# A change to a kernel

A Trainium2 kernel in raw Bass. Each change is traced through the code before it is run; then its result is given, and at the end why.

## The inputs

From the reference program:

~~~python
kernel_name = 'mk_macaron_d1_jaxref_r8_70c780'
~~~

The reference program's inputs, by name, type and shape:

~~~text
L0_attn_x: float32 [4, 1024, 128]
L0_attn_Wq: float32 [128, 128]
L0_attn_bq: float32 [128]
L0_attn_Wk: float32 [128, 128]
L0_attn_bk: float32 [128]
L0_attn_Wv: float32 [128, 128]
L0_attn_bv: float32 [128]
L0_attn_Wp: float32 [128, 128]
L0_attn_bp: float32 [128]
L0_ffn_wqkv: float32 [2, 128, 1536]
L0_ffn_q_scale: float32 [2, 64]
L0_ffn_k_scale: float32 [2, 64]
L0_ffn_wo: float32 [2, 512, 128]
L0_ffn_ln_g: float32 [2, 128]
L0_ffn_ln_b: float32 [2, 128]
L0_ffn_w1: float32 [2, 128, 682]
L0_ffn_b1: float32 [2, 682]
L0_ffn_w2: float32 [2, 341, 128]
L0_ffn_b2: float32 [2, 128]
~~~

## The kernel

This version passes the check below. Parts that the changes do not touch are left out, as marked.

~~~python
from contextlib import ExitStack
import numpy as np
import concourse.bass as bass
from concourse import mybir
FP32 = mybir.dt.float32
BF16 = mybir.dt.bfloat16
ALU = mybir.AluOpType
ACT = mybir.ActivationFunctionType
AX = mybir.AxisListType
P = 128
B, T, C = 4, 1024, 128
NT = T // P
LAYERS = 2
FH, FD, WIN = 8, 64, 64
PAIRS = FH // 2
INNER = FH * FD
HID = int(C * 4 * 2 / 3)
CH = 3
HC = -(-HID // CH)
QK_SCALE = 8.0
H, DH = 16, 8
QUADS = H // 4
PARTS = 3
KROWS = PARTS * PARTS * DH
UNITS = 64
LEAD = UNITS - 8
# ... lines 27 to 33 stand in the diff
    half = np.arange(0, FD, 2, dtype=np.float32)
    inv = (np.float32(1.0) / np.float32(10000.0) ** (half / np.float32(FD))).astype(np.float32)
    t = np.arange(T, dtype=np.float32)
    freqs = (t[:, None] * inv[None, :]).astype(np.float32)
    freqs = np.concatenate([freqs, freqs], axis=-1)
    base = ((half + np.float32(0.4 * FD)) / np.float32(1.4 * FD)).astype(np.float32)
    power = ((t - T // 2) / np.float32(WIN // 2)).astype(np.float32)
    scale = (base[None, :].astype(np.float64) ** power[:, None]).astype(np.float32)
    scale = np.concatenate([scale, scale], axis=-1)
    cos, sin = np.cos(freqs), np.sin(freqs)
    sign = np.concatenate([-np.ones(FD // 2), np.ones(FD // 2)]).astype(np.float32)
    out = np.empty((2, T, 2, FD), np.float32)
    out[0, :, 0] = cos * scale * np.float32(QK_SCALE)
    out[1, :, 0] = sin * scale * sign * np.float32(QK_SCALE)
    out[0, :, 1] = cos / scale
    out[1, :, 1] = sin / scale * sign
    return np.ascontiguousarray(out.reshape(2, NT, P, 2, FD).transpose(0, 2, 1, 3, 4))
C_ID, C_CENTRE, C_MASK_Q = 0, P, 2 * P
C_MASK_K = C_MASK_Q + 4 * P
C_END = C_MASK_K + 2 * WIN
def constants():
    c = np.zeros((P, C_END), np.float32)
    c[:, C_ID:C_ID + P] = np.eye(P)
    c[:, C_CENTRE:C_CENTRE + P] = np.eye(P) - 1.0 / P
    i, j = np.arange(WIN)[:, None], np.arange(WIN)[None]
    causal, back = j <= i, i <= j
    rows = np.empty((2, 2, WIN, P), np.float32)
    for later in range(2):
        rows[later, 0] = np.concatenate([np.where(back & bool(later), 0, MASKED), np.where(causal, 0, MASKED)], axis=1)
        rows[later, 1] = np.concatenate([np.where(back, 0, MASKED), np.where(causal, 0, MASKED)], axis=1)
    for head in range(2):
        c[head * WIN:(head + 1) * WIN, C_MASK_Q:C_MASK_K] = rows.transpose(2, 0, 1, 3).reshape(WIN, 4 * P)
    for k, mask in enumerate((rows[0, 0], rows[1, 0])):
        c[:, C_MASK_K + k * WIN:C_MASK_K + (k + 1) * WIN] = mask.T
    return c
class Memory:
    def __init__(self):
        self.used_semaphores = []
def semaphore(nc, m, ctx, name):
    handle = ctx.enter_context(nc.semaphore(name))
    m.used_semaphores.append(handle)
    return handle
def clear_semaphores(nc, m):
    numbers = sorted(handle.num for handle in m.used_semaphores)
    while numbers:
        run = 1
        while run < len(numbers) and numbers[run] == numbers[0] + run:
            run += 1
        nc.sync.sem_clear(range(numbers[0], numbers[0] + run))
        del numbers[:run]
    m.used_semaphores.clear()
    nc.all_engine_barrier()
class LayerNorm:
    def __init__(self, nc, m, ctx, name, dst):
        self.nc, self.m, self.dst = nc, m, dst
        self.sq, self.log_var, self.rstd = (
            ctx.enter_context(nc.sbuf_tensor(f"{name}_{n}", [P, 2, 512], FP32)) for n in ("sq", "log_var", "rstd"))
        self.centred, self.squared, self.varred, self.logged, self.rstd_ready, self.normed = (
            semaphore(nc, m, ctx, f"{name}_{n}")
            for n in ("centred", "squared", "varred", "logged", "rstd_ready", "normed"))
    def tensor(self, pe):
        nc, m, N = self.nc, self.m, B * T // 512
        for n in range(N + 1):
            if n < N:
# ... lines 98 to 108 left out
    def scalar(self, act):
        nc, m, N = self.nc, self.m, B * T // 512
        nc.scalar.preload_act_table_set("natural_log_exp_and_others")
        for n in range(N + 1):
            if n < N:
# ... lines 114 to 127 left out
    def vector(self, dve):
        nc, m, N = self.nc, self.m, B * T // 512
        for n in range(N):
# ... lines 131 to 146 left out
def setup_phase(nc, m, a, dst, binary, small_in, aw_in):
    ctx = ExitStack()
    with ctx:
        def sb(name, shape, dt=FP32):
            return ctx.enter_context(nc.sbuf_tensor(name, shape, dt))
        def sem(name):
            return semaphore(nc, m, ctx, name)
# ... lines 154 to 160 left out
        zeroed = sem("su_zeroed")
        x_in = sem("su_x_in")
        c_in = sem("su_c_in")
        w_in = sem("su_w_in")
        qkv_in = sem("su_qkv_in")
        t_in = sem("su_t_in")
        binary_out = sem("su_binary_out")
        summed, signs, scaled, turned, weights = (sem(f"su_{s}") for s in ("summed", "signs", "scaled", "turned", "weights"))
# ... lines 169 to 171 left out
        ready = sem("su_ready")
        x_tr = sem("su_x_tr")
        x_ev = sem("su_x_ev")
        bias_mm = sem("su_bias_mm")
        bias_done = sem("su_bias_done")
        tables = sem("su_tables")
# ... lines 178 to 183 left out
        def _(sp):
# ... lines 185 to 188 left out
            sp.wait_ge(zeroed, 1)
# ... lines 190 to 205 left out
        def _(pool):
# ... lines 207 to 210 left out
            nc.gpsimd.memset(m.mean_ones[:, :], 1.0 / C).then_inc(zeroed, 1)
            for i, name in enumerate(("Wq", "Wk", "Wv", "Wp")):
                pool.dma_start(w[:, i, :], a["L0_attn_" + name]).then_inc(aw_in, 16)
            pool.wait_ge(zeroed, 1)
# ... lines 215 to 235 left out
        def _(dve):
# ... lines 237 to 247 left out
            nc.vector.tensor_reduce(total[:, :], w[:, :, :], AX.X, ALU.add, apply_absolute_value=True)
            nc.vector.tensor_scalar(positive[:, :, :], w[:, :, :], 0.0, None, ALU.is_gt).then_inc(summed, 1)
            dve.wait_ge(summed, 1)
            nc.vector.scalar_tensor_tensor(neg_sign[:, :, :], w[:, :, :], 0.0, positive[:, :, :],
                                           ALU.is_lt, ALU.subtract).then_inc(signs, 1)
# ... lines 253 to 268 left out
            nc.vector.tensor_tensor(m.b1_all[:, :, :], m.bank[7][0:HC, 0:LAYERS * 2 * CH].rearrange("p (l k) -> p l k", l=LAYERS),
                                    b1_raw[:, :, :], ALU.add)
# ... lines 271 to 275 left out
        def _(pe):
# ... lines 277 to 286 left out
            pe.wait_ge(zeroed, 1)
# ... lines 288 to 300 left out
def ffn_phase(nc, m, name):
    ctx = ExitStack()
    with ctx:
        def sb(n, shape, dt=FP32):
            return ctx.enter_context(nc.sbuf_tensor(f"{name}_{n}", shape, dt))
        def sem(n):
            return semaphore(nc, m, ctx, f"{name}_{n}")
# ... lines 308 to 330 left out
        zeroed, ht_staged, x1_zero, x1_before = (
            sem(s) for s in ("zeroed", "ht_staged", "x1_zero", "x1_before"))
        kprev_done, vprev_done, vmix_done = ([sem(f"{s}{b}") for b in range(B)]
# ... lines 334 to 340 left out
        (qk_ready, v_ready, sq_ready, ss_ready, ssc_ready, rn_log, rn_ready,
         rot_done, add_done, qkn_ready, tr_ready, qk_evicted, rounded,
         v_evicted, s_ready, max_ready, d_ready, st_ready, p_ready,
         pv_ready, rd_ready, o_ready, ot_ready, ot_evicted) = [sem(s) for s in per_b]
        (wo_ready, x1_done, h2_staged, cen_ready, csq_ready, var_ready,
         lv_ready, rstd_ready, hn_ready, w2_ready, out_done) = [sem(s) for s in per_it]
        a_ready, g_ready, gelu_done, u_ready = sem("a_ready"), sem("g_ready"), sem("gelu_done"), sem("u_ready")
# ... lines 348 to 373 left out
        def turns(engine, turn, before_layer=None):
# ... lines 375 to 546 left out
        def _(act):
# ... lines 548 to 557 left out
            def values(n, b):
                if isinstance(n.it, int):
                    act.wait_ge(zeroed, 1)
# ... lines 561 to 572 left out
            def evict_qk(n, b):
                if isinstance(n.it, int):
                    act.wait_ge(zeroed, 2)
# ... lines 576 to 652 left out
        def _(dve):
# ... lines 654 to 677 left out
            def sums(n, b):
                nc.vector.tensor_reduce(ss[:, b, :], sq[b % 2][:, :].rearrange("p (h d) -> p h d", d=FD),
                                        AX.X, ALU.add).then_inc(ss_ready, 1)
# ... lines 681 to 710 left out
            def add_attention(f):
# ... lines 712 to 717 left out
                nc.vector.tensor_tensor(x1[:, :, 1:P + 1], G_BANK[:, :].rearrange("p (b t) -> p b t", b=B),
                                        x_in, ALU.add).then_inc(x1_done, 1)
# ... lines 720 to 725 left out
            def gate(f, k, alone=False):
                dve.wait_ge(a_ready, f.chunk(k))
                dve.wait_ge(gelu_done, f.chunk(k))
                nc.vector.scalar_tensor_tensor(u[:, k, :], ag_banks(k, alone)[0][0:HC, :], m.b1_all[:, f.l, k:k + 1], u[:, k, :],
                                               ALU.add, ALU.mult).then_inc(u_ready, 1)
            def add_gated(f):
# ... lines 732 to 734 left out
                nc.vector.scalar_tensor_tensor(x_out, G_BANK[:, :].rearrange("p (b t) -> p b t", b=B), m.b2_all[:, f.l:f.l + 1],
                                               x1[:, :, 1:P + 1], ALU.add, ALU.add).then_inc(out_done, 1)
                if f.l == LAYERS - 1:
# ... lines 738 to 740 left out
                    nc.vector.scalar_tensor_tensor(x, x_out, 0.5, x, ALU.mult, ALU.add)
# ... lines 742 to 793 left out
        def _(pool):
# ... lines 795 to 799 left out
            last.then_inc(zeroed, 1)
            for b in range(B):
                last = nc.gpsimd.memset(q_pad[b][:, :, :, :, :], 0.0)
            last.then_inc(zeroed, 1)
            def add(n, b):
                pool.wait_ge(rot_done, n.cur(b))
                nc.gpsimd.tensor_tensor(rot[b][:, :], rot[b][:, :], rot2[b % 2][:, :], ALU.add).then_inc(add_done, 1)
            def spread(n, b):
                pool.wait_ge(max_ready, n.cur(b))
                nc.gpsimd.tensor_tensor(diag[b % 2][:, :, :, :],
                                        neg_max[:, b, :].rearrange("p (j w) -> p w j", w=2).unsqueeze(3).broadcast_to([P, 2, PAIRS, P]),
                                        m.ident[:, :].unsqueeze(1).unsqueeze(1).broadcast_to([P, 2, PAIRS, P]),
                                        ALU.mult).then_inc(d_ready, 1)
            def turn(n, f, x):
                if n:
                    add(n, 2)
                    spread(n, 0)
                    spread(n, 1)
                    add(n, 3)
                if x:
                    add(x, 0)
                if n:
                    spread(n, 2)
                    spread(n, 3)
                if x:
                    add(x, 1)
            turns(pool, turn)
        @block.sync
        def _(sp):
            def stage(n):
                if not isinstance(n.it, int):
                    sp.lower_val(n.it + 1)
                    sp.wait_ge(zeroed, 1)
                sp.wait_ge(v_ready, n.prev(B - 1))
                sp.wait_ge(out_done, n.it + 1)
                for half in range(2):
                    rows = slice(64 * half, 64 * half + 64)
                    sp.dma_start(hT[rows, :, :], m.xs[rows, bass.ds(n.l, 1), :, bass.ds(n.t * P + (1 - half), P)]
                                 .rearrange("p a b t -> p (a b) t")).then_inc(ht_staged, 16)
            def keep(n, b):
                if isinstance(n.it, int):
                    sp.wait_ge(zeroed, 1)
                sp.wait_ge(st_ready, n.prev(b))
                sp.dma_start(k_blk[b][:, :, 0, :], k_blk[b][:, :, 2, :]).then_inc(kprev_done[b], 16)
                sp.wait_ge(pv_ready, n.prev(b))
                sp.dma_start(v_mix[b][0:64, :, :], v_cur[b][64:128, :, :]).then_inc(vprev_done[b], 16)
            def mix(n, b):
                sp.wait_ge(v_evicted, n.cur(b))
                sp.dma_start(v_mix[b][64:128, :, :], v_cur[b][0:64, :, :]).then_inc(vmix_done[b], 16)
            def turn(n, f, x):
                if n:
                    mix(n, 2)
                    mix(n, 3)
                if x:
                    stage(x)
                    keep(x, 0)
                    keep(x, 1)
                    mix(x, 0)
                    mix(x, 1)
# ... lines 859 to 865 stand in the diff
        else:
            v = scratch[which, bass.ds(b, 1), :, :, bass.ds(j * 4, 4), :]
        return v.rearrange("a i d h t -> (a i d) (h t)")
    sp.dma_start(Q[0:KROWS, :, :].rearrange("p h t -> p (h t)"),
                 quad(0).unsqueeze(0).broadcast_to([PARTS, PARTS * DH, 4 * T])).then_inc(done, 16)
    for i in range(PARTS):
# ... lines 872 to 877 stand in the diff
        return v[:, 0:2, :, at, :].rearrange("a i d h t -> (a i d) (h t)")
    for h in range(4):
        group = slice(32 * h, 32 * h + 32)
        sp.dma_start(Qm[group, :], head(0, h).unsqueeze(0).broadcast_to([2, 2 * DH, T])).then_inc(done, 16)
        for i in range(2):
            half = slice(32 * h + 16 * i, 32 * h + 16 * i + 16)
            sp.dma_start(Km[half, :], head(1, h)[i * DH:(i + 1) * DH].unsqueeze(0).broadcast_to([2, DH, T])).then_inc(done, 16)
def project_phase(nc, m, a, stream, V, Y, Q, K, Qm, Km, scratch, binary):
    N = B * T // 512
    ctx = ExitStack()
    with ctx:
        def sb(n, shape, dt=FP32):
            return ctx.enter_context(nc.sbuf_tensor(f"prj_{n}", shape, dt))
        def sem(n):
# ... lines 892 to 899 stand in the diff
            sem(s) for s in ("centred", "squared", "varred", "logged", "rstd_ready", "normed"))
        qk_ready, part1, rest_ready, part2, part3, v_ready, v_done = (
            sem(s) for s in ("qk_ready", "part1", "rest_ready", "part2", "part3", "v_ready", "v_done"))
        stored = [[sem(f"stored{b}{i}") for i in range(2)] for b in range(B)]
        third_stored = [[sem(f"third_stored{b}{i}") for i in range(2)] for b in range(B)]
        stacks, zeroed = sem("stacks"), sem("zeroed")
# ... lines 906 to 914 stand in the diff
                if n < N:
                    if n >= 2:
                        pe.wait_ge(normed, n - 1)
                    nc.tensor.matmul(cen_bank[n % 2][:, :], m.centre[:, :], m.X[:, n * 512:(n + 1) * 512],
                                     start=True, stop=True).then_inc(centred, 1)
                if 1 <= n <= N:
                    k = n - 1
                    pe.wait_ge(squared, k + 1)
                    if k >= 2:
                        pe.wait_ge(logged, k - 1)
                    nc.tensor.matmul(var_bank[k % 2][:, :], m.mean_ones[:, :], sq[:, k % 2, :],
                                     start=True, stop=True).then_inc(varred, 1)
                if n == 2:
                    pe.wait_ge(loaded, 16 * 5)
                if n >= 2:
                    k = n - 2
                    pe.wait_ge(normed, k + 1)
                    for u in (2 * k, 2 * k + 1):
                        if u >= 3:
                            pe.wait_ge(rest_ready, u - 2)
                        nc.tensor.matmul(qk_bank[u % 3][:, :], m.att_w[:, u % 2, :], stream(k),
                                         start=True, stop=True).then_inc(qk_ready, 1)
                    if k >= 1:
                        pe.wait_ge(v_done, k)
                    for i in range(4):
                        last = nc.tensor.matmul(v_bank[:, i * P:(i + 1) * P], stream(k)[:, i * P:(i + 1) * P],
                                                m.att_w[:, 2, :], start=True, stop=True)
                    last.then_inc(v_ready, 1)
        @block.scalar
        def _(act):
            nc.scalar.preload_act_table_set("natural_log_exp_and_others")
            for n in range(N + 2):
                if n < N:
                    act.wait_ge(centred, n + 1)
                    if n >= 2:
                        act.wait_ge(varred, n - 1)
                    nc.scalar.activation(sq[:, n % 2, :], cen_bank[n % 2][:, :], ACT.Square).then_inc(squared, 1)
                if 1 <= n <= N:
                    k = n - 1
                    act.wait_ge(varred, k + 1)
                    nc.scalar.activation(log_var[:, k % 2, :], var_bank[k % 2][:, :], ACT.Ln,
                                         bias=m.eps[:, :]).then_inc(logged, 1)
                    act.wait_ge(logged, k + 1)
                    if k >= 2:
                        act.wait_ge(normed, k - 1)
                    nc.scalar.activation(rstd[:, k % 2, :], log_var[:, k % 2, :], ACT.Exp,
                                         scale=-0.5).then_inc(rstd_ready, 1)
                if n == 2:
                    act.wait_ge(loaded, 16 * 5)
# ... lines 964 to 977 stand in the diff
                    dve.wait_ge(rstd_ready, k + 1)
                    nc.vector.tensor_tensor(stream(k), cen_bank[k % 2][:, :], rstd[:, k % 2, :], ALU.mult).then_inc(normed, 1)
                if n == 2:
                    dve.wait_ge(loaded, 16 * 5)
                if n >= 2:
                    k = n - 2
                    for u in (2 * k, 2 * k + 1):
                        dve.wait_ge(part1, u + 1)
# ... lines 986 to 1033 stand in the diff
        def sb(n, shape, dt=FP32):
            return ctx.enter_context(nc.sbuf_tensor(f"att_{n}", shape, dt))
        def sem(n):
            return semaphore(nc, m, ctx, f"att_{n}")
        vq = [sb(f"vq{s}", [P, NT, 4, DH + 1]) for s in range(SLOTS)]
        Qm, Km = Qm + [sb("Qm2", [P, T], BF16)], Km + [sb("Km2", [P, T], BF16)]
        probs = [sb(f"probs{r}", [P, 4, 512]) for r in range(2)]
        neg_half = sb("neg_half", [P, SLOTS, 32, 2])
        neg_max = sb("neg_max", [P, 2, 16])
        m_rows = sb("m_rows", [16, 2, P], BF16)
        o_sb = m.xs[:, 1, 2, 1:1025].rearrange("p (k n) -> p k n", k=2)
        rden = sb("rden", [P, 2, 4, 4])
        (set_up, ring_filled, ring_freed, combined, slot_free, rows_in, e_filled, e_done, av_done,
# ... lines 1047 to 1053 stand in the diff
        def e_slot(e):
            return m.psum[:, 3 + 2 * e:5 + 2 * e, :]
        def ring_uses(ahead, first):
            uses = [[] for _ in range(STEPS)]
            for u in range(UNITS):
                k = LEAD + u
                if ahead or k < UNITS:
                    uses[u // 4].append(("max", k // UNITS, k % UNITS))
                    if k in (UNITS + 1, UNITS + UNITS // 2 + 1):
                        uses[u // 4].append(("rows", 0, 1) if k == UNITS + 1 else ("rows", 1, 0))
            if not ahead:
                uses[UNITS // 4 - LEAD // 4].append(("rows", 0, 1))
            if not first:
                uses[2].append(("out", -1, 1))
            uses[10].append(("out", 0, 0))
            return uses
        USES = UNITS + 4
        BEFORE = LEAD + 1
        first_uses = [("max", 0, u) for u in range(LEAD)]
        first_uses.insert(UNITS // 2 + 2, ("rows", 0, 0))
        class Quad:
            def __init__(self, i, c):
                self.i, self.c = i, c
                self.n = i * SLOTS + c
# ... lines 1078 to 1085 stand in the diff
                return ring[(self.used + local) % 3]
            def step(self, u):
                return self.i * (SLOTS * STEPS) + (self.c * STEPS + u + 1)
            def pairs(self, u, e):
                return self.i * (SLOTS * STEPS * 2) + ((self.c * STEPS + u) * 2 + e + 1)
            def rows(self, qc, ahead=0):
                return self.i * (SLOTS * 2) + ((self.c + ahead) * 2 + qc + 1)
            def half(self, qc, ahead=0):
                return self.i * (SLOTS * 2) + ((self.c + ahead) * 2 + qc + 1)
        def body(engine, turn):
            turn(Quad(0, 0), True, False)
            rounds = (B * QUADS - 2) // SLOTS
            with engine.Fori(0, rounds) as i:
                for c in range(SLOTS):
                    turn(Quad(i, c + 1), True, True)
            for n in range(rounds * SLOTS + 1, B * QUADS):
                turn(Quad((n - 1) // SLOTS, (n - 1) % SLOTS + 1), n < B * QUADS - 1, True)
        @block.tensor
        def _(pe):
            def fill(use, q, bank, freed):
                if freed is not None:
                    pe.wait_ge(ring_freed, freed)
                if use[0] == "max":
# ... lines 1109 to 1115 stand in the diff
                elif use[0] == "rows":
                    _, ahead, qc = use
                    pe.wait_ge(combined, q.rows(qc, ahead))
                    last = nc.tensor.transpose(bank[0:16, 0:P], neg_max[:, qc, :], m.ident[:, :])
                else:
                    _, ahead, qc = use
                    pe.wait_ge(o_evicted, q.half(qc, ahead) + 1)
                    for i in range(4):
                        last = nc.tensor.transpose(bank[:, i * P:(i + 1) * P], o_sb[:, qc, i * P:(i + 1) * P], m.ident[:, :])
                last.then_inc(ring_filled, 1)
            pe.wait_ge(set_up, 1)
            start = Quad(0, 0)
            for k, use in enumerate(first_uses):
                fill(use, start, ring[k % 3], k - 2 if k >= 3 else None)
            def scores(q, u, e):
                qc, kt = u // NT, u % NT
                pe.wait_ge(e_done, q.pairs(u, e))
                for h in (2 * e, 2 * e + 1):
                    last = nc.tensor.matmul(e_slot(e)[:, h % 2, :], K[q.slot()][:, h, kt * P:(kt + 1) * P],
                                            Q[q.slot()][:, h, qc * 512:(qc + 1) * 512], start=True, stop=True)
                last.then_inc(e_filled, 1)
            def products(q, u, ahead=0):
                qc, kt = u // NT, u % NT
                if kt == 0:
                    pe.wait_ge(o_evicted, q.half(qc, ahead))
                pe.wait_ge(e_done, q.pairs(u + ahead * STEPS, 1) + 2)
                for h in range(4):
                    last = nc.tensor.matmul(O[32 * h:32 * h + DH + 1, :], vq[q.slot(ahead)][:, kt, h, :], probs[u % 2][:, h, :],
                                            start=kt == 0, stop=kt == NT - 1)
                last.then_inc(av_done, 1)
# ... lines 1146 to 1151 stand in the diff
                    scores(q, u, 0)
                    scores(q, u, 1)
                    for k, use in enumerate(uses + [None] * (4 - len(uses))):
                        if k == 2 and u:
                            products(q, u - 1)
                        elif k == 2 and later:
                            products(q, STEPS - 1, -1)
                        if use:
                            fill(use, q, q.bank(local), q.ring(local) - 3)
                            local += 1
                if not more:
                    products(q, STEPS - 1)
                    fill(("out", 0, 1), q, q.bank(local), q.ring(local) - 3)
            body(pe, turn)
        @block.scalar
        def _(act):
            def evict(q, qc, ahead=0):
                act.wait_ge(av_done, q.step(NT * qc + NT - 1 + ahead * STEPS) + 2)
                act.wait_ge(rd_ready, q.half(qc, ahead))
                nc.scalar.activation(o_sb[:, qc, :], O[:, :], ACT.Copy).then_inc(o_evicted, 1)
            def turn(q, more, later):
                for u in range(STEPS):
                    for e in range(2):
                        act.wait_ge(e_filled, q.pairs(u, e))
                        if e == 0:
                            act.wait_ge(av_done, q.step(u))
                        nc.scalar.activation(probs[u % 2][:, 2 * e:2 * e + 2, :], e_slot(e), ACT.Exp,
                                             scale=float(DH) ** -0.5).then_inc(e_done, 1)
                    if u == 0 and later:
                        evict(q, 1, -1)
                    if u == NT:
                        evict(q, 0)
                if not more:
                    evict(q, 1)
            act.sem_inc(e_done, 2)
            act.sem_inc(av_done, 2)
            act.sem_inc(rd_ready, 2)
            act.sem_inc(o_evicted, 1)
            body(act, turn)
        @block.vector
        def _(dve):
            def drain(use, q, bank, filled):
                dve.wait_ge(ring_filled, filled)
                if use[0] == "max":
                    _, ahead, u = use
                    h, qt, kc = u % 4, u // 8, u // 4 % 2
                    row = qt // 4 * 16 + h * 4 + qt % 4
                    last = nc.vector.tensor_reduce(neg_half[:, q.slot(ahead), row, kc:kc + 1], bank[:, :], AX.X, ALU.max, negate=True)
                elif use[0] == "rows":
                    last = nc.vector.tensor_copy(m_rows[:, use[2], :], bank[0:16, 0:P])
                else:
                    _, ahead, qc = use
                    out = bank[:, :].rearrange("p (i g r) -> p i g r", i=4, g=4)
                    nc.vector.reciprocal(rden[:, qc, :, :], out[:, :, :, DH]).then_inc(rd_ready, 1)
                    dve.wait_ge(rd_ready, q.half(qc, ahead) + 2)
                    b, j = (q.n + ahead) // QUADS, (q.n + ahead) % QUADS
# ... lines 1208 to 1210 left out
            def combine(q, use, uses_done):
                what, ahead, u = use
                if what != "max" or u % (UNITS // 2) != UNITS // 2 - 1:
                    return
                qc = u // (UNITS // 2)
                dve.wait_ge(ring_freed, uses_done)
                nc.vector.tensor_tensor(neg_max[:, qc, :], neg_half[:, q.slot(ahead), 16 * qc:16 * qc + 16, 0],
                                        neg_half[:, q.slot(ahead), 16 * qc:16 * qc + 16, 1], ALU.min).then_inc(combined, 1)
            def stage(q, ahead):
                k = q.n + ahead
                src = V[:, bass.ds(k // QUADS * NT, NT), bass.ds(k % QUADS * 32, 32)].rearrange("p t (h d) -> p t h d", h=4)
                nc.vector.tensor_copy(vq[q.slot(ahead)][:, :, :, 0:DH], src).then_inc(v_staged, 1)
            start = Quad(0, 0)
            for s in range(SLOTS):
                nc.vector.memset(vq[s][:, :, :, :], 1.0)
            nc.vector.memset(O[:, :], 0.0).then_inc(set_up, 1)
            dve.wait_ge(set_up, 1)
            stage(start, 0)
            for k, use in enumerate(first_uses):
                drain(use, start, ring[k % 3], k + 1)
                combine(start, use, k + 1)
            def turn(q, more, later):
                local = 0
                for u, uses in enumerate(ring_uses(more, not later)):
                    for use in uses:
                        drain(use, q, q.bank(local), q.ring(local))
                        combine(q, use, q.ring(local))
                        local += 1
                    if u == 3 and more:
                        stage(q, 1)
                if not more:
                    drain(("out", 0, 1), q, q.bank(local), q.ring(local))
            body(dve, turn)
        @block.sync
        def _(sp):
            def rows(q, ahead, qc, written):
                sp.wait_ge(ring_freed, written)
                for h in range(4):
                    row = Q[q.slot(ahead)][KROWS:KROWS + 1, h, qc * 512:(qc + 1) * 512]
                    sp.dma_start(row.rearrange("a (t q) -> a t q", t=4), m_rows[4 * h:4 * h + 4, qc, :]).then_inc(rows_in, 16)
            rows(Quad(0, 0), 0, 0, UNITS // 2 + 3)
            def turn(q, more, later):
                order = [use for step in ring_uses(more, not later) for use in step]
                rows(q, 0, 1, q.ring(order.index(("rows", 0, 1))))
                if more:
                    rows(q, 1, 0, q.ring(order.index(("rows", 1, 0))))
            body(sp, turn)
        @block.gpsimd
        def _(pool):
            def turn(q, more, later):
                order = [use for step in ring_uses(more, not later) for use in step]
                quads_left = not isinstance(q.n, int) or q.n < B * QUADS - 2
                if quads_left and later:
                    pool.wait_ge(ring_freed, q.ring(order.index(("out", -1, 1))))
# ... lines 1265 to 1273 stand in the diff
    ctx = ExitStack()
    with ctx:
        def sem(n):
            return semaphore(nc, m, ctx, f"outp_{n}")
        yT = ctx.enter_context(nc.sbuf_tensor("outp_yT", [P, 2, 512], FP32))
        turned, evicted, projected, added = (sem(s) for s in ("turned", "evicted", "projected", "added"))
        block = ctx.enter_context(nc.Block())
        @block.tensor
        def _(pe):
            for n in range(N + 1):
                if n < N:
                    if n >= 2:
                        pe.wait_ge(evicted, n - 1)
                    for i in range(4):
                        last = nc.tensor.transpose(m.bank[n % 2][:, i * P:(i + 1) * P], Y[:, 4 * n + i, :], m.ident[:, :])
                    last.then_inc(turned, 1)
                if n >= 1:
                    k = n - 1
                    pe.wait_ge(evicted, k + 1)
                    if k >= 2:
                        pe.wait_ge(added, k - 1)
                    nc.tensor.matmul(m.bank[2 + k % 2][:, :], m.att_w[:, 3, :], yT[:, k % 2, :],
                                     start=True, stop=True).then_inc(projected, 1)
        @block.scalar
        def _(act):
            for n in range(N):
                act.wait_ge(turned, n + 1)
                if n >= 2:
                    act.wait_ge(projected, n - 1)
                nc.scalar.activation(yT[:, n % 2, :], m.bank[n % 2][:, :], ACT.Copy).then_inc(evicted, 1)
        @block.vector
        def _(dve):
            for n in range(N):
                x = m.X[:, n * 512:(n + 1) * 512]
                dve.wait_ge(projected, n + 1)
                nc.vector.scalar_tensor_tensor(x, m.bank[2 + n % 2][:, :], m.att_bias[:, 2:3], x,
                                               ALU.add, ALU.add).then_inc(added, 1)
def store_phase(nc, m, a):
    ctx = ExitStack()
    with ctx:
        rows = ctx.enter_context(nc.sbuf_tensor("st_rows", [P, B * NT, C], FP32))
        back = semaphore(nc, m, ctx, "st_back")
        evicted = semaphore(nc, m, ctx, "st_evicted")
        stored = semaphore(nc, m, ctx, "st_stored")
        block = ctx.enter_context(nc.Block())
        N = B * NT // 4
        @block.tensor
        def _(pe):
            for n in range(N):
                if n >= 4:
                    pe.wait_ge(evicted, n - 3)
                for i in range(4):
                    last = nc.tensor.transpose(m.bank[n % 4][:, i * P:(i + 1) * P], m.X[:, (4 * n + i) * P:(4 * n + i + 1) * P], m.ident[:, :])
                last.then_inc(back, 1)
        @block.vector
        def _(dve):
            for n in range(N):
# ... lines 1331 to 1333 left out
        def _(sp):
            for b in range(B):
                sp.wait_ge(evicted, (b + 1) * NT // 4)
                sp.dma_start(a["out"][b].rearrange("(t p) c -> p t c", p=P), rows[:, b * NT:(b + 1) * NT, :]).then_inc(stored, 16)
            sp.wait_ge(stored, 16 * B)
def build(nc, a):
    ctx = ExitStack()
    with ctx:
        m = Memory()
        def sb(name, shape, dt=FP32):
            return ctx.enter_context(nc.sbuf_tensor(name, shape, dt))
# ... lines 1345 to 1347 left out
        m.X = sb("X", [P, B * T])
        m.xs = sb("xs", [P, 2, B, T + 1])
# ... lines 1350 to 1363 left out
        scratch = nc.dram_tensor("qk_parts", (2, B, PARTS, DH, H, T), BF16, kind="Internal").ap()
# ... lines 1365 to 1371 left out
        with ExitStack() as branch:
            m.att_w, m.att_bias, m.bv_row, V, Y = (
                branch.enter_context(nc.sbuf_tensor(name, shape, FP32)) for name, shape in (
                    ("att_w", [P, 4, C]), ("att_bias", [P, 3]), ("bv_row", [P, C]),
                    ("V", [P, B * NT, C]), ("Y", [P, B * NT, C])))
            Q, K = ([branch.enter_context(nc.sbuf_tensor(f"{name}{s}", [ROWS, 4, T], BF16)) for s in range(SLOTS)]
                    for name in ("Q", "K"))
            Qm, Km = ([branch.enter_context(nc.sbuf_tensor(f"{name}{s}", [P, T], BF16)) for s in range(2)]
                      for name in ("Qm", "Km"))
            project_phase(nc, m, a, stream, V, Y, Q, K, Qm, Km, scratch, binary)
            clear_semaphores(nc, m)
            attention_phase(nc, m, a, V, Y, Q, K, Qm, Km, scratch)
# ... lines 1384 to 1396 left out
def kernel(**inputs):
# ... lines 1398 to 1400 left out
    arrays = {name: np.ascontiguousarray(inputs[name]) for name in INPUTS}
# ... lines 1402 to 1404 left out
    a["out"] = nc.dram_tensor("out", (B, T, C), FP32, kind="ExternalOutput").ap()
# ... lines 1406 to 1408 left out
~~~

## The check

Each version is built for the chip and then run in the instruction-level simulator with its race detector on. The run must end, and the outputs must be finite and agree with the reference within bounds. A version can fail by a data race, a semaphore race, a deadlock, NaN or inf, wrong values, a read of memory that it has not written, or a refusal by the build. The simulator fills memory that was never written with NaN and refuses most reads of bytes that still belong to an earlier tile. The race detector takes semaphore waits and drains, with what follows from them, as order. Queue order serves between TensorE's matmuls and transposes, except in the row-tile case below; on another engine it does not order a compute instruction's write after an earlier compute instruction's read, whatever the distance. It also counts as data races, when nothing orders them, two engines on one PSUM bank and 32-partition quadrant, reads included; two matmuls from different row tiles of one tiling mode into one bank and quadrant; and two Pool instructions in which different Q7 cores both read or both write the same 16 partitions, the cores being counted from each operand's start partition. A wait on an engine's compute instruction covers its earlier compute instructions. Most reads of SBUF or PSUM bytes last written under another tensor's name are refused, padding included.

## Change 1, to the kernel above

~~~diff
--- before.py
+++ after.py
@@ -27,7 +27,9 @@
 STEPS = 16
 SLOTS = 3
 ROWS = 96
-LOADS = 1 + PARTS + 12
+LOADS = 1 + PARTS
+M_LOADS = 12
+ONES_BF16 = float(np.array([0x3F803F80], np.uint32).view(np.float32)[0])
 MROWS = 4 * DH
 MASKED = -1e30
 def rotary_tables():
@@ -859,7 +861,7 @@
                     keep(x, 2)
                     keep(x, 3)
             turns(sp, turn)
-def load_stacks(sp, a, scratch, Q, K, Qm, Km, b, j, done):
+def load_stacks(sp, scratch, Q, K, b, j, done):
     def quad(which):
         if isinstance(b, int):
             v = scratch[which, b:b + 1, :, :, 4 * j:4 * j + 4, :]
@@ -872,6 +874,7 @@
         rows = slice(i * PARTS * DH, (i + 1) * PARTS * DH)
         sp.dma_start(K[rows, :, :].rearrange("p h t -> p (h t)"),
                      quad(1)[i * DH:(i + 1) * DH].unsqueeze(0).broadcast_to([PARTS, DH, 4 * T])).then_inc(done, 16)
+def load_max_stacks(sp, scratch, Qm, Km, b, j, done):
     def head(which, h):
         v = scratch[which, b:b + 1] if isinstance(b, int) else scratch[which, bass.ds(b, 1)]
         at = slice(4 * j + h, 4 * j + h + 1) if isinstance(b, int) else bass.ds(j * 4 + h, 1)
@@ -892,8 +895,11 @@
             return semaphore(nc, m, ctx, f"prj_{n}")
         passing = Y[:, :, :].rearrange("p t c -> p (t c)")
         sq, log_var, rstd = (passing[:, i * 1024:(i + 1) * 1024].rearrange("p (k n) -> p k n", k=2) for i in range(3))
-        SLOT = 8
-        parts = sb("parts", [P, SLOT, PARTS, 512], BF16)
+        SLOT = 4
+        parts = sb("parts", [P, SLOT, PARTS, T], BF16)
+        def part(u, i):
+            n = u // 2
+            return parts[:, (2 * (n // 2) + u % 2) % SLOT, i, (n % 2) * 512:(n % 2 + 1) * 512]
         rest = m.xs[:, 1, 0, 1:1025].rearrange("p (k n) -> p k n", k=2)
         loaded = sem("loaded")
         centred, squared, varred, logged, rstd_ready, normed = (
@@ -906,9 +912,8 @@
         ctx.enter_context(nc.allow_non_contiguous_dma(reason="a few columns of parameters"))
         block = ctx.enter_context(nc.Block())
         cen_bank, var_bank, qk_bank, v_bank = m.bank[0:2], m.bank[2:4], m.bank[4:7], m.bank[7]
-        def part_rows(u, i):
-            n = u // 2
-            return scratch[u % 2, n // 2, i, :, :, (n % 2) * 512:(n % 2 + 1) * 512].rearrange("d h t -> h d t")
+        def part_rows(which, b, i):
+            return scratch[which, b, i, :, :, :].rearrange("d h t -> h d t")
         @block.tensor
         def _(pe):
             for n in range(N + 2):
@@ -964,14 +969,14 @@
                 if n >= 2:
                     for u in (2 * n - 4, 2 * n - 3):
                         act.wait_ge(qk_ready, u + 1)
-                        if u >= SLOT:
-                            act.wait_ge(stored[(u - SLOT) // 4][u % 2], 16 * 2 * 2)
-                            act.wait_ge(third_stored[(u - SLOT) // 4][u % 2], 16 * 2)
-                        nc.scalar.activation(parts[:, u % SLOT, 0, :], qk_bank[u % 3][:, :], ACT.Identity,
+                        if u // 4 >= 2:
+                            act.wait_ge(stored[u // 4 - 2][u % 2], 16 * 2)
+                            act.wait_ge(third_stored[u // 4 - 2][u % 2], 16)
+                        nc.scalar.activation(part(u, 0), qk_bank[u % 3][:, :], ACT.Identity,
                                              bias=m.att_bias[:, u % 2:u % 2 + 1]).then_inc(part1, 1)
         @block.vector
         def _(dve):
-            nc.vector.memset(K[1][64:ROWS, :, :], 1.0).then_inc(zeroed, 1)
+            nc.vector.memset(K[1][64:ROWS, :, :].rearrange("p h t -> p (h t)").bitcast(FP32), ONES_BF16)
             for n in range(1, N + 2):
                 if n <= N:
                     k = n - 1
@@ -986,48 +991,44 @@
                         if u >= 2:
                             dve.wait_ge(part3, u - 1)
                         nc.vector.scalar_tensor_tensor(rest[:, u % 2, :], qk_bank[u % 3][:, :], m.att_bias[:, u % 2:u % 2 + 1],
-                                                       parts[:, u % SLOT, 0, :], ALU.add, ALU.subtract).then_inc(rest_ready, 1)
+                                                       part(u, 0), ALU.add, ALU.subtract).then_inc(rest_ready, 1)
                         dve.wait_ge(rest_ready, u + 1)
-                        nc.vector.tensor_copy(parts[:, u % SLOT, 1, :], rest[:, u % 2, :]).then_inc(part2, 1)
+                        nc.vector.tensor_copy(part(u, 1), rest[:, u % 2, :]).then_inc(part2, 1)
                     dve.wait_ge(v_ready, k + 1)
                     nc.vector.tensor_tensor(V[:, 4 * k:4 * k + 4, :], v_bank[:, :].rearrange("p (i o) -> p i o", i=4),
                                             m.bv_row[:, :].unsqueeze(1).broadcast_to([P, 4, C]), ALU.add).then_inc(v_done, 1)
         @block.gpsimd
         def _(pool):
-            nc.gpsimd.memset(Q[0][64:ROWS, :, :], 0.0)
-            nc.gpsimd.memset(K[0][64:ROWS, :, :], 1.0)
-            nc.gpsimd.memset(Q[1][64:ROWS, :, :], 0.0).then_inc(zeroed, 1)
-            pool.wait_ge(zeroed, 2)
+            for tile, value in ((Q[0], 0.0), (K[0], ONES_BF16), (Q[1], 0.0), (Q[2], 0.0), (K[2], ONES_BF16)):
+                nc.gpsimd.memset(tile[64:ROWS, :, :].rearrange("p h t -> p (h t)").bitcast(FP32), value).then_inc(zeroed, 1)
+            pool.wait_ge(zeroed, 5)
             for u in range(2 * N):
                 pool.wait_ge(part2, u + 1)
-                nc.gpsimd.tensor_tensor(parts[:, u % SLOT, 2, :], rest[:, u % 2, :], parts[:, u % SLOT, 1, :],
-                                        ALU.subtract).then_inc(part3, 1)
-                pool.wait_ge(part3, u + 1)
-                pool.dma_start(part_rows(u, 2), parts[:, u % SLOT, 2, :]).then_inc(third_stored[u // 4][u % 2], 16)
-            nc.gpsimd.memset(Q[2][64:ROWS, :, :], 0.0)
-            nc.gpsimd.memset(K[2][64:ROWS, :, :], 1.0)
+                nc.gpsimd.tensor_tensor(part(u, 2), rest[:, u % 2, :], part(u, 1), ALU.subtract).then_inc(part3, 1)
+                if u % 4 >= 2:
+                    pool.wait_ge(part3, u + 1)
+                    pool.dma_start(part_rows(u % 2, u // 4, 2), parts[:, (2 * (u // 4) + u % 2) % SLOT, 2, :]).then_inc(third_stored[u // 4][u % 2], 16)
         @block.sync
         def _(sp):
             sp.dma_start(m.att_w[:, :, :], binary).then_inc(loaded, 16)
             for i, name in enumerate(("bq", "bk", "bp")):
                 sp.dma_start(m.att_bias[:, i:i + 1], a["L0_attn_" + name].rearrange("(p a) -> p a", a=1)).then_inc(loaded, 16)
             sp.dma_start(m.bv_row[:, :], a["L0_attn_bv"].rearrange("(a n) -> a n", a=1).broadcast_to([P, C])).then_inc(loaded, 16)
-            for u in range(2 * N):
-                n = u // 2
-                for i in range(2):
-                    sp.wait_ge((part1, part2)[i], u + 1)
-                    sp.dma_start(part_rows(u, i), parts[:, u % SLOT, i, :]).then_inc(stored[n // 2][u % 2], 16)
-                if u == 5:
-                    sp.wait_ge(zeroed, 2)
+            for b in range(B):
+                for which in range(2):
+                    u = 4 * b + 2 + which
+                    for i in range(2):
+                        sp.wait_ge((part1, part2)[i], u + 1)
+                        sp.dma_start(part_rows(which, b, i), parts[:, (2 * b + which) % SLOT, i, :]).then_inc(stored[b][which], 16)
+                if b == 1:
                     for which in range(2):
-                        sp.wait_ge(stored[0][which], 16 * 2 * 2)
-                        sp.wait_ge(third_stored[0][which], 16 * 2)
-                    load_stacks(sp, a, scratch, Q[0], K[0], Qm[0], Km[0], 0, 0, stacks)
-            for b in range(1, B):
+                        sp.wait_ge(stored[0][which], 16 * 2)
+                    load_max_stacks(sp, scratch, Qm[0], Km[0], 0, 0, stacks)
+            for b in range(B):
                 for which in range(2):
-                    sp.wait_ge(stored[b][which], 16 * 2 * 2)
-                    sp.wait_ge(third_stored[b][which], 16 * 2)
-            sp.wait_ge(stacks, 16 * LOADS)
+                    sp.wait_ge(stored[b][which], 16 * 2)
+                    sp.wait_ge(third_stored[b][which], 16)
+            sp.wait_ge(stacks, 16 * M_LOADS)
 def attention_phase(nc, m, a, V, Y, Q, K, Qm, Km, scratch):
     ctx = ExitStack()
     with ctx:
@@ -1047,7 +1048,7 @@
          o_evicted, rd_ready, v_staged) = (sem(s) for s in (
              "set_up", "ring_filled", "ring_freed", "combined", "slot_free", "rows_in", "e_filled",
              "e_done", "av_done", "o_evicted", "rd_ready", "v_staged"))
-        stack_in = [sem(f"stack_in{s}") for s in range(SLOTS)]
+        stack_in, max_in = ([sem(f"{name}{s}") for s in range(SLOTS)] for name in ("stack_in", "max_in"))
         block = ctx.enter_context(nc.Block())
         ring = m.bank[0:3]
         O = m.bank[7]
@@ -1078,8 +1079,10 @@
                 self.used = BEFORE + c * USES - (1 if c else 0)
             def slot(self, ahead=0):
                 return (self.c + ahead) % SLOTS
-            def stack(self, ahead):
-                return (self.i + ((self.c + ahead) // SLOTS + (self.slot(ahead) != 0))) * (16 * LOADS)
+            def stack(self):
+                return self.i * (16 * LOADS) + 16 * LOADS * (self.c // SLOTS + 1)
+            def max_stack(self, ahead):
+                return (self.i + ((self.c + ahead) // SLOTS + (self.slot(ahead) != 0))) * (16 * M_LOADS)
             def ring(self, local):
                 return self.i * (SLOTS * USES) + (self.used + local + 1)
             def bank(self, local):
@@ -1109,7 +1112,7 @@
                     _, ahead, u = use
                     h, qt, kc = u % 4, u // 8, u // 4 % 2
                     if u == 0 and not (isinstance(q.n, int) and q.n + ahead < 1):
-                        pe.wait_ge(stack_in[q.slot(ahead)], q.stack(ahead))
+                        pe.wait_ge(max_in[q.slot(ahead)], q.max_stack(ahead))
                     rows = slice(32 * h, 32 * h + MROWS)
                     last = nc.tensor.matmul(bank[:, :], Qm[q.slot(ahead)][rows, qt * P:(qt + 1) * P],
                                             Km[q.slot(ahead)][rows, kc * 512:(kc + 1) * 512], start=True, stop=True)
@@ -1146,6 +1149,7 @@
             def turn(q, more, later):
                 local = 0
                 pe.wait_ge(v_staged, q.n + 1)
+                pe.wait_ge(stack_in[q.slot()], q.stack())
                 for u, uses in enumerate(ring_uses(more, not later)):
                     if u % NT == 0:
                         pe.wait_ge(rows_in, q.rows(u // NT) * 64)
@@ -1265,9 +1269,11 @@
                     pool.sem_inc(slot_free, 1)
                 if quads_left:
                     k = q.n + 2
-                    load_stacks(pool, a, scratch, Q[q.slot(2)], K[q.slot(2)], Qm[q.slot(2)], Km[q.slot(2)],
-                                k // QUADS, k % QUADS, stack_in[q.slot(2)])
-            load_stacks(pool, a, scratch, Q[1], K[1], Qm[1], Km[1], 0, 1, stack_in[1])
+                    load_max_stacks(pool, scratch, Qm[q.slot(2)], Km[q.slot(2)], k // QUADS, k % QUADS, max_in[q.slot(2)])
+                    load_stacks(pool, scratch, Q[q.slot(2)], K[q.slot(2)], k // QUADS, k % QUADS, stack_in[q.slot(2)])
+            load_stacks(pool, scratch, Q[0], K[0], 0, 0, stack_in[0])
+            load_max_stacks(pool, scratch, Qm[1], Km[1], 0, 1, max_in[1])
+            load_stacks(pool, scratch, Q[1], K[1], 0, 1, stack_in[1])
             body(pool, turn)
 def output_phase(nc, m, Y):
     N = B * T // 512
~~~

### Trace

1. Hunks in order.
- Constants: `LOADS = 1 + PARTS` (4), `M_LOADS = 12`, and `ONES_BF16`, a float with bits 0x3F803F80.
- `load_stacks` is cut in two: Q/K in one function, Qm/Km in `load_max_stacks`.
- `parts` goes from [P, 8, 3, 512] to [P, 4, 3, 1024] bf16, addressed through `part(u, i)`.
- `part_rows` names a whole batch row of `scratch`.
- ACT: new reuse waits on `stored` and `third_stored`.
- DVE: the K[1] memset goes through an FP32 view and loses its increment; the copies use `part`.
- Pool: five FP32-view memsets, `wait_ge(zeroed, 5)`, one third-part store per (batch, which).
- SP: one store per (batch, which, part); only Qm[0]/Km[0] are loaded in this phase.
- Attention: `max_in` semaphores, `stack()` and `max_stack()`, a PE wait at each turn's start, and Pool loads of Q[0]/K[0].

2. Load counts. `load_stacks` issues one Q DMA and PARTS=3 K DMAs: 4 = LOADS. `load_max_stacks` issues, for each of 4 heads, one Qm and two Km DMAs: 12 = M_LOADS. All calls drop `a` and match the new argument lists. Km's halves at 32h and 32h+16 and Qm's 32 rows per head fill all 128 partitions, so no Qm/Km row is left unwritten.

3. `parts` indexing. Bytes per partition are 8·3·512·2 = 24576 before and 4·3·1024·2 = 24576 after, so there is no growth.
- u=0: n=0, slot 0, columns 0:512. u=1: slot 1, columns 0:512. u=2: n=1, slot 0, columns 512:1024.
- u=4: slot 2; u=7: slot 3, upper half; u=8: n=4, slot 4%4=0; u=15: n=7, slot 7%4=3, upper half.

The DMA sources `(2 * b + which) % SLOT` and `(2 * (u // 4) + u % 2) % SLOT` give the same slots. Destination `scratch[which, b, i]` is (DH, H, T), turned to (16, 8, 1024) against a [128, 1024] source. That is the former pairing with 1024 columns in place of 512.

4. Is a part stored before both halves exist? For b=0, which=0, SP waits `part1 >= 3`. Increments arrive from ACT for u=0,1,2 in turn, so columns 0:512 from u=0 are included. For i=1, `part2 >= 3` does the same for DVE. For b=3, which=1, u=15 and the wait is 16, the last value of 2N=16. Pool stores at u=2,3,6,7,…,15 after `pool.wait_ge(part3, u + 1)`, which needs the increments of u-2 as well. Both halves are therefore written.

5. Can a slot be overwritten while a DMA reads it? At u=8 ACT waits `stored[0][0] >= 32` and `third_stored[0][0] >= 16`. Two DMAs feed the first and one the second, each adding 16, so the full counts mean all three ended; by the Trainium skill's DMA page only the full count means that the data landed. DVE follows through `part1`, Pool through `part2`.

The compute readers need the same check. DVE's read of part(0,0) precedes `part2`, which SP waited for before the store that ACT waits on. Pool's read of part(0,1) precedes `part3`, which precedes the third store. u=10 meets the same semaphores for its half, and u=12 uses `stored[1][0]`. WAR is covered.

6. Deadlock in the projection? ACT at u=8 needs stores issued after u=2 and u=3 passed through ACT, DVE and Pool; none of those depends on u=8. SP at b=1 issues the b=1 stores first, then waits `stored[0][which] >= 32`, already in flight. The b=2 stores come later, but ACT needs `stored[1]` only at u=12. No cycle forms.

7. `load_max_stacks` in SP drops the wait on `third_stored[0]`. Does it read part 2? `v[:, 0:2, :, at, :]` takes parts 0 and 1 only, and those are exactly what `stored[0][which]` counts. It also drops the `zeroed` wait, but Qm/Km were never memset. The end waits `stacks >= 192` = 12·16. All `stored` reach 32 and `third_stored` 16 before the phase ends, so the attention phase's reads of `scratch` come after every write.

8. The memsets. [32, 4, 1024] bf16 flattens to [32, 4096] and views as [32, 2048] FP32, start byte aligned to 4. The fp32 value with bits 0x3F803F80 is an ordinary number near 1.0019, so it writes 0x3F80 in both halves: bf16 1.0. The tensor's name does not change under the view. Rows 72 to 95 of every K hold ones and of Q zeros; later Q row 72 is filled by `rows`. Q[0], K[0], Q[1], Q[2], K[2] on Pool and K[1] on DVE cover all six.

9. Pool cores: a memset starting at partition 64 puts core 0 on 64–79, while `tensor_tensor` from partition 0 puts core 4 there. The Trainium skill's GPSIMD page says consecutive Pool instructions are no barrier between cores. `pool.wait_ge(zeroed, 5)` now stands after all five increments and before the first `tensor_tensor`; only Pool increments `zeroed`. In the loop, u and u+1 without a wait between share the same partition mapping and write different bytes. `rest` is guarded by DVE's `part3 >= u - 1`.

10. K[1]'s memset has no increment: who orders it before the Pool load of K[1] rows 64:72? It is DVE's first instruction; Pool waits `part2 >= 1`, a later DVE instruction, and a wait covers the engine's earlier ones. Pool itself then issues the load. PE sees it through `stack_in[1]`. For slots 0 and 2, Pool waited for its memsets by step 9.

11. `stack()` by hand, 64 per load.
- Quad(0,0): slot 0, 64, the new start load.
- Quad(0,1): slot 1, 64. Quad(0,2): slot 2, 64. Quad(0,3): n=3, slot 0, 64·2 = 128, the second slot-0 load.
- Quad(1,1): n=4, slot 1, 128. Quad(4,3): n=15, slot 0, 256+128 = 384, the sixth load of quads 0,3,6,9,12,15.

`max_stack`: slot 0's first load is outside `max_in`. Quad 3 as c+ahead=3, i=0 gives 1·192, its first counted load. Quad 4 as c=3, ahead=1 gives 0+1+1 = 2 loads on slot 1 (quads 1 and 4). Quad 0 is skipped by `q.n + ahead < 1`, and its load ended under `stacks`.

12. Reload hazards. Turn n loads quad n+2 into quad n-1's slot, after `ring_freed` reaches the ("out", -1, 1) drain. That drain follows `o_evicted`, then all products and thus the scores of quad n-1, and its max reads came earlier. So Q, K, Qm and Km of the slot are free. Turn 0 fills slot 2 unused. Row 72, written by SP, lies outside loads of rows 0:72.

Could increments of two loads mix on one semaphore? The second slot-0 stack load is issued in turn 1 after quad 0's output, hence after PE passed `stack_in[0] >= 64`. The max waits pass earlier still. No mixing.

13. Does the turn-start wait stall for ever? PE's turn n needs the load issued in Pool's turn n-2, whose condition lies in step 2 of PE's turn n-2. Turns 0 and 1 use start loads and turn 2 an unconditional one. This closes.

14. Weighing. Nothing found fails. The riskiest new access is the load of Q[0]/K[0] in the attention phase, read by `scores` in turn 0; `pe.wait_ge(stack_in[q.slot()], q.stack())` with 64 closes it. The residue is the builder's handling of the FP32 view in `memset`, where the bytes and alignment are legal. The forecast is a pass.

Verdict before the run: it passes the check (chance of passing: 88 in 100).

### Result

The version passed the check. It also gave the right result on a Trainium2 chip.

## Why change 1 passed

A near version failed with a data race:

~~~text
RaceCondition: Serialization hazard (Pool instruction with Q7 core 0 writing SBUF partitions 64-79 then Pool instruction with Q7 core 4 writing SBUF partitions 64-79): the earlier instruction is Pool instruction #165 and engine Pool is only synchronized with Pool instructions through #160 when the current instruction issues; two Q7 cores both reading, or both writing, the same 16 SBUF partitions at the same time can corrupt data and hang the Pool engine (seen on trn2 hardware). Make the Pool engine wait for the earlier instruction's completion before it issues the current one.
Earlier instruction:
[cut]
~~~

From that version to this one:

~~~diff
--- before.py
+++ after.py
@@ -909,5 +909,5 @@
         stored = [[sem(f"stored{b}{i}") for i in range(2)] for b in range(B)]
         third_stored = [[sem(f"third_stored{b}{i}") for i in range(2)] for b in range(B)]
-        stacks = sem("stacks")
+        stacks, zeroed = sem("stacks"), sem("zeroed")
         ctx.enter_context(nc.allow_non_contiguous_dma(reason="a few columns of parameters"))
         block = ctx.enter_context(nc.Block())
@@ -1001,5 +1001,6 @@
         def _(pool):
             for tile, value in ((Q[0], 0.0), (K[0], ONES_BF16), (Q[1], 0.0), (Q[2], 0.0), (K[2], ONES_BF16)):
-                nc.gpsimd.memset(tile[64:ROWS, :, :].rearrange("p h t -> p (h t)").bitcast(FP32), value)
+                nc.gpsimd.memset(tile[64:ROWS, :, :].rearrange("p h t -> p (h t)").bitcast(FP32), value).then_inc(zeroed, 1)
+            pool.wait_ge(zeroed, 5)
             for u in range(2 * N):
                 pool.wait_ge(part2, u + 1)
~~~

The change has all five Pool memsets (`Q[0]`, `K[0]`, `Q[1]`, `Q[2]`, `K[2]`) in front of the subtraction loop; those of `Q[2]` and `K[2]` stood after it before. Each covers `tile[64:ROWS, ...]`, so core 0 writes partitions 64-79. The next Pool compute instruction, the `tensor_tensor` into `part(u, 2)`, starts at partition 0, so core 4 writes 64-79.

The rule comes from the message: two Q7 cores must not both write the same 16 partitions unless Pool first waits for the earlier instruction. The Trainium skill's GPSIMD page supports it, since consecutive Pool instructions are no barrier between the cores.

`.then_inc(zeroed, 1)` on each memset and `pool.wait_ge(zeroed, 5)` supply that wait. Only Pool increments `zeroed`, so 5 means all five memsets have ended.

The near version lacked both. Its `pool.wait_ge(part2, u + 1)` waits for DVE, which says nothing of Pool's memsets. The message has Pool synchronized only through #160 when #165 is still open; #165 is likely the last memset, `K[2]`, and the later instruction the first `tensor_tensor`.

In the kernel before the change, `pool.wait_ge(zeroed, 2)` covered the three early memsets, and `pool.wait_ge(part3, u + 1)` in every trip ordered the loop before the two late ones.

The trace in hindsight. The forecast was right. Step 9 decided it: it set core 0 against core 4 on partitions 64–79 and closed the pair with `pool.wait_ge(zeroed, 5)`, the line the near version lacked.

One slip, in step 6: "ACT at u=8 needs stores issued after u=2 and u=3". With `u % 2` equal to 0, u=8 waits only for `stored[0][0]` and `third_stored[0][0]`, issued after u=2; u=3 serves u=9. The absence of a cycle stands. The other counts hold when recounted.

The result settles the doubt of step 14 about `memset` through the FP32 view: it builds and gives the right result, on the chip too.

To carry over. When Pool memsets that start at partition 64 are moved in front of Pool work that starts at partition 0, check that a Pool wait that covers those memsets, or an explicit Pool drain, stands in between; a wait on a DVE semaphore does not cover them unless DVE's own waits covered them.
